# A change to a kernel

A Trainium2 kernel in raw Bass. Each change is traced through the code before it is run; then its result is given, and at the end why.

## The inputs

From the reference program:

~~~python
kernel_name = 'mk_seq_preln_d1_jaxref_r8_418462'
_drawn_inputs = setup_inputs
def setup_inputs(seed: int=0):
    np.random.seed(seed)
    _w = jnp.asarray
    def _L0_attn_setup():
        import jax, jax.numpy as jnp
        import numpy as np
        key = jax.random.key(seed)
        k1, k2, k3 = jax.random.split(key, 3)
        B, S, D, N = (2, 256, 128, 16)
        H = D // N
        x = jax.random.normal(k1, (B, S, D), dtype=jnp.float32)
        W_qkv = jax.random.normal(k2, (N, D, 3 * H), dtype=jnp.float32) / np.sqrt(D).astype(np.float32)
        W_out = jax.random.normal(k3, (N, H, D), dtype=jnp.float32) / np.sqrt(D).astype(np.float32)
        return {'x': x, 'W_qkv': W_qkv, 'W_out': W_out}
    _L0_attn_in = _L0_attn_setup()
    def _L0_ffn_setup():
        import jax, jax.numpy as jnp
        import numpy as np
        E, K = (8, 2)
        B, S, H, F = (2, 256, 128, 512)
        EPS = 1e-12
        def _expert_ffn(xf, Wi_e, bi_e, Wg_e, bg_e, Wo_e, bo_e, g_e, b_e):
            h = jax.nn.gelu(xf @ Wi_e + bi_e, approximate=False) * jax.nn.sigmoid(xf @ Wg_e + bg_e)
            r = xf + (h @ Wo_e + bo_e)
            mu = jnp.mean(r, axis=-1, keepdims=True)
            var = jnp.mean(jnp.square(r - mu), axis=-1, keepdims=True)
            return (r - mu) * jax.lax.rsqrt(var + EPS) * g_e + b_e
        key = jax.random.key(seed)
        ks = jax.random.split(key, 8)
        s = 0.02
        return {'x': jax.random.normal(ks[0], (B, S, H), jnp.float32), 'Wr': jax.random.normal(ks[1], (H, E), jnp.float32) * s, 'br': jnp.zeros((E,), jnp.float32), 'Wi': jax.random.normal(ks[2], (E, H, F), jnp.float32) * s, 'bi': jnp.zeros((E, F), jnp.float32), 'Wg': jax.random.normal(ks[3], (E, H, F), jnp.float32) * s, 'bg': jnp.zeros((E, F), jnp.float32), 'Wo': jax.random.normal(ks[4], (E, F, H), jnp.float32) * s, 'bo': jnp.zeros((E, H), jnp.float32), 'gamma': jnp.ones((E, H), jnp.float32), 'beta': jnp.zeros((E, H), jnp.float32)}
    _L0_ffn_in = _L0_ffn_setup()
    _d = {'L0_attn_x': _L0_attn_in['x'], 'L0_attn_W_qkv': _L0_attn_in['W_qkv'], 'L0_attn_W_out': _L0_attn_in['W_out'], 'L0_ffn_Wr': _L0_ffn_in['Wr'], 'L0_ffn_br': _L0_ffn_in['br'], 'L0_ffn_Wi': _L0_ffn_in['Wi'], 'L0_ffn_bi': _L0_ffn_in['bi'], 'L0_ffn_Wg': _L0_ffn_in['Wg'], 'L0_ffn_bg': _L0_ffn_in['bg'], 'L0_ffn_Wo': _L0_ffn_in['Wo'], 'L0_ffn_bo': _L0_ffn_in['bo'], 'L0_ffn_gamma': _L0_ffn_in['gamma'], 'L0_ffn_beta': _L0_ffn_in['beta']}
    _x0 = _d['L0_attn_x']
    _d['L0_attn_x'] = jax.random.normal(jax.random.fold_in(jax.random.key(seed), 1), (16, 512, 128), dtype=_x0.dtype)
    del _x0
    return _d
def setup_inputs(seed=0):
    import zlib
    import numpy as np
    out = dict(_drawn_inputs(seed))
    spreads = {'L0_ffn_br': (0.0, 0.1),
     'L0_ffn_bi': (0.0, 0.8),
     'L0_ffn_bg': (0.0, 0.8),
     'L0_ffn_bo': (0.0, 0.34),
     'L0_ffn_gamma': (1.0, 0.2),
     'L0_ffn_beta': (0.0, 0.1)}
    factors = {'L0_ffn_Wi': 5.908, 'L0_ffn_Wg': 8.0, 'L0_ffn_Wo': 5.387}
    for name, (base, spread) in spreads.items():
        noise = np.random.default_rng([zlib.crc32(name.encode()), seed]).standard_normal(out[name].shape)
        drawn = base * np.exp(spread * noise) if base else spread * noise
        out[name] = jnp.asarray(drawn.astype(out[name].dtype))
    for name, factor in factors.items():
        out[name] = (out[name] * factor).astype(out[name].dtype)
    return out
~~~

## The kernel

This version passes the check below. Parts that the changes do not touch are left out, as marked.

~~~python
import concourse.bass as bass
from concourse import mybir
from contextlib import ExitStack
def attention_and_routed_experts(nc, x, w_qkv, w_out, wr, br, wi, bi, wg, bg, wo, bo, gamma, beta, out,
                                 BATCHES=16):
    F32, F32R, BF16, I32 = mybir.dt.float32, mybir.dt.float32r, mybir.dt.bfloat16, mybir.dt.int32
    ALU, ACT, AX = mybir.AluOpType, mybir.ActivationFunctionType, mybir.AxisListType
    B, S, D = x.shape
    NH, _, HD3 = w_qkv.shape
    HD = HD3 // 3
    E, _, F = wi.shape
    P = 128
    NT = S // P
    G = 4
    NG = NH // G
# ... lines 16 to 21 left out
    with ctx:
        part = ctx
        def sb(name, shape, dt=F32):
            return part.enter_context(nc.sbuf_tensor(name, shape, dt))
# ... lines 26 to 29 left out
        x1_d = nc.dram_tensor("x1_scratch", (BATCHES * S, D), F32).ap()
        xn2_d = nc.dram_tensor("xn2_scratch", (BATCHES * S, D), F32).ap()
# ... lines 32 to 47 left out
        logits = sb("logits", [P, BATCHES * NT, E])
# ... lines 49 to 60 left out
        q_stack = sb("q_stack", [P, NG, S], F32R)
        k_stack = sb("k_stack", [P, NG, S], F32R)
# ... lines 63 to 89 left out
        x1_done = sem("x1_done")
# ... lines 91 to 95 left out
        q_stacked = [sem(f"q_stacked{g}") for g in range(NG)]
        k_stacked = [sem(f"k_stacked{g}") for g in range(NG)]
# ... lines 98 to 106 left out
        pv_read = sem("pv_read")
# ... lines 108 to 112 left out
        x1_stored = sem("x1_stored")
        xn2_stored = sem("xn2_stored")
# ... lines 115 to 119 left out
        def use(name, b):
            if isinstance(b, int) and b < 0:
                return HEAD.index(name) + 1
            order = MISC_LAST if isinstance(b, int) and b == BATCHES - 1 else MISC
# ... lines 124 to 139 left out
        def items(phase):
            a, bg_, pvg, _, order = phase
            for kind, k in order:
                if kind == "A" and a is None or kind in ("B", "mT") and bg_ is None \
                        or kind in ("PV", "OT") and pvg is None:
                    continue
                yield kind, k
        def passes(eng, body, n):
            if n > 1:
                with eng.Fori(0, n - 1) as b:
                    body(b, False)
            body(n - 1, True)
        def wait_apart(eng, sem_, value):
            if not isinstance(value, int):
                value = eng.to_reg(value)
                eng.wait_ge(consts, 1)
            eng.wait_ge(sem_, value)
        block = attention.enter_context(nc.Block())
        @block.sync
        def _(sp):
            qkv_v = w_qkv.rearrange("n d h -> d n h")
            for w, c in ((wq, 0), (wk, 1), (wv, 2)):
                sp.dma_start(w[:, :].rearrange("d (n h) -> d n h", h=HD),
                             qkv_v[:, :, c * HD:(c + 1) * HD]).then_inc(w_loaded, 16)
            sp.dma_start(wout[:, :], w_out.rearrange("n h d -> (n h) d")).then_inc(w_loaded, 16)
            sp.dma_start(wr_sb[:, :], wr).then_inc(w_loaded, 16)
            sp.dma_start(br_bc[:, :], br.rearrange("(a e) -> a e", a=1).broadcast_to([P, E])).then_inc(w_loaded, 16)
            def load_x(nb):
                if not (isinstance(nb, int) and nb == 0):
                    wait_apart(sp, ln1_done, nb)
                sp.dma_start(x_in[:, :, :], x[nb, :, :].rearrange("(i p) d -> p i d", p=P)).then_inc(x_loaded, 16)
            def stack(nb, first):
                for g in range(NG):
                    if g == 0:
                        wait_apart(sp, hi_done, 2 * nb + 2)
                        wait_apart(sp, lo_done, 2 * nb + 2)
                    if not first:
                        wait_apart(sp, st_written, (nb - 1) * (NG * NB_) + NB_ * (g + 1))
                        wait_apart(sp, kpad_done, (nb - 1) * NH + G * (g + 1))
                    sp.dma_start(q_stack[MROW:P, g, :].bitcast(F32), zeros[MROW:P, :]).then_inc(q_stacked[g], 16)
                    for c in range(TERMS):
                        rows = slice(32 * c, 32 * c + 32)
                        src = slice(32 * g, 32 * g + 32)
# ... lines 183 to 196 stand in the diff
            sp.wait_ge(consts, 1)
# ... lines 198 to 205 stand in the diff
            def c_(ins):
                nonlocal n
                n += 1
                ins.then_inc(const_a, 1)
                pool.wait_ge(const_a, n)
            c_(pool.memset(ident[:, :], 0.0))
            c_(pool.affine_select(out=ident[:, :], in_=ident[:, :], compare_op=ALU.not_equal, fill=1.0, base=0,
                                  pattern=[[-1, P]], channel_multiplier=1))
            c_(pool.tensor_copy(identb[:, :], ident[:, :]))
            c_(pool.memset(maskneg[:, :], 0.0))
            c_(pool.affine_select(out=maskneg[:, :], in_=maskneg[:, :], compare_op=ALU.is_ge, fill=MASK, base=0,
                                  pattern=[[-1, P]], channel_multiplier=1))
            c_(pool.memset(fold[:, :], 0.0))
            for half in (0, -P // 2):
                c_(pool.affine_select(out=fold[:, :], in_=fold[:, :], compare_op=ALU.not_equal, fill=1.0, base=half,
                                      pattern=[[-1, P // 2]], channel_multiplier=1))
            c_(pool.memset(ones_col[:, :], 1.0))
            c_(pool.memset(rowmask[:, :], 1.0))
            for c in range(TERMS):
                part = rowmask[32 * c:32 * c + 32, :]
                c_(pool.affine_select(out=part, in_=part, compare_op=ALU.is_ge, fill=0.0, base=0,
                                      pattern=[[-HD, G]], channel_multiplier=1))
# ... lines 228 to 241 left out
            def causal_zeros(b, g):
                for j in range(G):
                    wait_apart(pool, exp_done, b * (NG * NB_) + NB_ * g + 3 * (j + 1))
# ... lines 245 to 260 left out
            passes(pool, body, BATCHES)
        @block.tensor
        def _(pe):
# ... lines 264 to 282 left out
            def a_step(nb, g, s):
                i, pair = s // 2, s % 2
                n = nb * (NG * NA) + NA * g + s
# ... lines 286 to 289 left out
                if not (isinstance(nb, int) and nb == 0 and g == 0 and s < 2):
                    pe.wait_ge(sa_read, n - 1)
                width = max(2 * P, P * (i + 1))
                for h in range(2):
                    nc.tensor.matmul(sa[:, s % 2, h, 0:width], q_stack[:, g, i * P:(i + 1) * P],
                                     k_pad[:, G * g + 2 * pair + h, 0:width], start=True, stop=True)
                    last = nc.tensor.matmul(sa[:, s % 2, h, i * P:(i + 1) * P], identb[:, :], maskneg[:, :],
                                            start=False, stop=True, skip_group_check=True)
                last.then_inc(sa_written, 1)
            def b_step(b, g, t):
                j, part = t // 3, t % 3
                n = b * (NG * NB_) + NB_ * g + t
                if t == 0:
                    pe.wait_ge(act_sb, b * NG + g + 1)
                if g > 0 or t >= 2:
                    pe.wait_ge(exp_done, n - 1)
                h = G * g + j
                buf = st[:, t % 2, :]
                if part == 0:
                    mm = [(0, 0, 512)]
                elif part == 1:
                    mm = [(1, 0, 384)]
                else:
                    mm = [(3, 0, 256), (2, 256, 256)]
                for kk, at, w in mm:
                    last = nc.tensor.matmul(buf[:, at:at + w], k_pad[:, h, kk * P:(kk + 1) * P],
                                            q_stack[:, g, S - w:S], start=True, stop=True)
                last.then_inc(st_written, 1)
            def pv_part(b, g, kk):
# ... lines 319 to 326 stand in the diff
                                            probs[:, g % 2, j, PT_OFF[kk]:PT_OFF[kk] + w],
                                            start=(kk == 0), stop=True, skip_group_check=True)
                if kk == NT - 1:
                    last.then_inc(pv_written, 1)
            def body(b, last_pass):
                for phase in phases(last_pass):
                    a, bg_, pvg, with_prep, _ = phase
                    if with_prep:
                        prep(b)
                    for kind, k in items(phase):
                        if kind == "A":
                            a_step(b + 1 if a == 0 else b, a, k)
                        elif kind == "mT":
                            misc_free(f"mT{bg_}", b)
                            pe.wait_ge(sa_read, b * (NG * NA) + NA * (bg_ + 1))
                            for i in range(NT):
                                last = nc.tensor.transpose(misc[0:MROW + G, i * P:(i + 1) * P],
                                                           neg_max[:, bg_ % 2, i, :], ident[:, :])
                            last.then_inc(misc_written, 1)
                        elif kind == "B":
                            b_step(b, bg_, k)
                        elif kind == "PV":
                            pv_part(b, pvg, k)
                        elif kind == "V":
# ... lines 351 to 357 stand in the diff
                            last.then_inc(misc_written, 1)
                        elif kind == "RT":
                            misc_free("RT", b)
                            pe.wait_ge(om_done, (b + 1) * NG)
                            for h in range(HD):
                                last = nc.tensor.matmul(misc[:, h * (P // 2):(h + 1) * (P // 2)],
                                                        o_masked[:, h, :, :, :].rearrange("p n i c -> p (n i c)"),
                                                        fold[:, :], start=True, stop=True)
                            last.then_inc(misc_written, 1)
                        elif kind == "R2":
                            misc_free("R2", b)
                            for i in range(NT):
                                last = nc.tensor.transpose(misc[:, i * P:(i + 1) * P], attn_T[:, i * P:(i + 1) * P],
                                                           ident[:, :])
                            last.then_inc(misc_written, 1)
                        elif kind == "XT":
                            misc_free("XT", b)
                            pe.wait_ge(ln2_done, b + 1)
                            for i in range(NT):
                                last = nc.tensor.transpose(misc[:, i * P:(i + 1) * P], xn2[:, i, :], ident[:, :])
                            last.then_inc(misc_written, 1)
                        elif kind == "LG":
                            misc_free("LG", b)
# ... lines 381 to 390 left out
            passes(pe, body, BATCHES)
        @block.scalar
        def _(act):
            act.wait_ge(consts, 1)
            def copy_misc(name, b, out_, in_, scale=1.0, extra=None):
                act.wait_ge(misc_written, use(name, b))
                ins = nc.scalar.activation(out_, in_, ACT.Copy, scale=scale)
                ins.then_inc(misc_read, 1)
                return ins
            def hi_part(name, b, out_, scale):
                act.wait_ge(misc_written, use(name, b))
                nc.scalar.activation(out_, misc[:, :], ACT.Copy, scale=scale).then_inc(hi_done, 1)
            def prep(b):
                copy_misc("xnT", b, xnT[:, :], misc[:, :])
                for c in range(NG):
                    if not (isinstance(b, int) and b < 0):
                        act.wait_ge(q_stacked[c], 16 * (TERMS + 1) * (b + 1))
                        act.wait_ge(k_stacked[c], 16 * TERMS * (b + 1))
                hi_part("Q", b, q_hi[:, :], SCALE)
                hi_part("K", b, k_hi[:, :], 1.0)
            def values(b):
                act.wait_ge(misc_written, use("V", b))
                if not (isinstance(b, int) and b < 0):
                    act.wait_ge(pv_written, (b + 1) * NG)
                nc.scalar.activation(v_aug[:, :, :, 0:HD],
                                     misc[:, :].rearrange("p (i n h) -> p i n h", i=NT, h=HD),
# ... lines 417 to 422 stand in the diff
                for phase in phases(last_pass):
                    a, bg_, pvg, with_prep, _ = phase
                    if with_prep:
                        prep(b)
                    for kind, k in items(phase):
                        if kind == "mT":
                            act.wait_ge(misc_written, use(f"mT{bg_}", b))
                            nc.scalar.activation(q_stack[MROW:MROW + G, bg_, :], misc[MROW:MROW + G, :],
                                                 ACT.Copy).then_inc(act_sb, 1)
                            act.wait_ge(act_sb, b * NG + bg_ + 1)
                            act.sem_inc(misc_read, 1)
                        elif kind == "B":
                            j, part = k // 3, k % 3
                            n = b * (NG * NB_) + NB_ * bg_ + k + 1
                            act.wait_ge(st_written, n)
                            if k == 0 and bg_ >= 2:
                                act.wait_ge(pv_written, b * NG + bg_ - 1)
                            lo, w, at = ((0, 512, 0), (512, 384, 0), (896, 384, 128))[part]
                            nc.scalar.activation(probs[:, bg_ % 2, j, lo:lo + w], st[:, k % 2, at:at + w],
                                                 ACT.Exp).then_inc(exp_done, 1)
                        elif kind == "PV" and k == NT - 1:
                            act.wait_ge(pv_written, b * NG + pvg + 1)
                            if pvg > 0:
                                act.wait_ge(misc_written, use(f"OT{pvg - 1}", b))
                            nc.scalar.activation(pv_sb[:, :], pv[:, :], ACT.Copy).then_inc(pv_read, 1)
# ... lines 448 to 456 left out
            passes(act, body, BATCHES)
        @block.vector
        def _(dve):
# ... lines 460 to 462 left out
            BEFORE, PER_PASS = 2, 2 + NG + 2
            done = [0]
            def link(ins, b, apart=False):
                done[0] += 1
                ins.then_inc(dve_chain, 1)
                if isinstance(b, int) and b < 0:
# ... lines 469 to 473 left out
            def layernorm(src, dst, st_, mv_, rs_, b, var_done, rstd_done, batch, ready):
# ... lines 475 to 482 left out
                for i in range(NT):
                    last = nc.vector.tensor_scalar(dst[:, i, :], src[:, i, :], mv_[:, i, 0:1], rs_[:, i:i + 1],
                                                   ALU.subtract, ALU.mult)
                last.then_inc(ready, 1)
            def prep(b):
                dve.wait_ge(x_loaded, 16 * (b + 2))
                layernorm(x_in, xn, stats, mv, rstd, b, var1_done, rstd1_done, b + 1, ln1_done)
                for c in range(NG):
                    if not (isinstance(b, int) and b < 0):
                        dve.wait_ge(q_stacked[c], 16 * (TERMS + 1) * (b + 1))
                        dve.wait_ge(k_stacked[c], 16 * TERMS * (b + 1))
                for name, hi, lo, scale, k in (("Q", q_hi, q_lo, SCALE, 1), ("K", k_hi, k_lo, 1.0, 2)):
                    dve.wait_ge(hi_done, 2 * (b + 1) + k)
                    nc.vector.scalar_tensor_tensor(lo[:, :], misc[:, :], scale, hi[:, :].bitcast(F32),
                                                   ALU.mult, ALU.subtract).then_inc(lo_done, 1)
                    dve.wait_ge(lo_done, 2 * (b + 1) + k)
                    dve.sem_inc(misc_read, 1)
            def pad_keys(nb, g, first):
                dve.wait_ge(k_stacked[g], 16 * TERMS * (nb + 1))
                if not first:
                    dve.wait_ge(st_written, (nb - 1) * (NG * NB_) + NB_ * (g + 1))
                for j in range(G):
                    nc.vector.tensor_scalar(k_pad[:, G * g + j, :], k_stack[:, g, :].bitcast(F32), rowmask[:, j:j + 1],
                                       None, ALU.mult).then_inc(kpad_done, 1)
            def reduce_step(nb, g, s):
                i, pair = s // 2, s % 2
                n = nb * (NG * NA) + NA * g + s + 1
# ... lines 510 to 519 left out
            def body(b, last_pass):
                done[0] = 0
                k_ = [0]
                for phase in phases(last_pass):
                    a, bg_, pvg, with_prep, _ = phase
# ... lines 525 to 530 left out
                    if pvg == 3 and not last_pass:
                        pad_keys(b + 1, 1, False)
                    for kind, k in items(phase):
                        if kind == "A":
                            nb = b + 1 if a == 0 else b
                            if k == 0:
                                if a >= 2:
                                    dve.wait_ge(misc_written, use(f"mT{a - 2}", b))
                                elif a == 0:
                                    dve.wait_ge(misc_written, use("mT2", b))
                            reduce_step(nb, a, k)
                        elif kind == "OT":
                            dve.wait_ge(misc_written, use(f"OT{pvg}", b))
                            ot = misc[:, :].rearrange("p (i j c) -> p i j c", i=NT, j=G)
                            link(nc.vector.reciprocal(rden[:, :, :], ot[:, :, :, HD]), b)
                            if pvg == 0 and (not isinstance(b, int) or b > 0):
                                dve.wait_ge(misc_written, use("RT", b - 1))
                            for c in range(2):
                                half = slice(c * (P // 2), (c + 1) * (P // 2))
                                dst = o_masked[half, :, G * pvg:G * pvg + G, :, c].rearrange("p h j i -> p i j h")
                                last = nc.vector.tensor_tensor(
                                    dst, ot[half, :, :, 0:HD],
                                    rden[half, :, :].unsqueeze(3).broadcast_to([P // 2, NT, G, HD]), ALU.mult)
                            last.then_inc(om_done, 1)
                            dve.wait_ge(om_done, b * NG + pvg + 1)
                            dve.sem_inc(misc_read, 1)
                        elif kind == "R2":
# ... lines 558 to 568 stand in the diff
                            dve.wait_ge(misc_written, use("LG", b))
                            nc.vector.tensor_tensor(logits[:, bass.ds(b * NT, NT), :],
                                                    misc[:, 0:NT * E].rearrange("p (i e) -> p i e", i=NT),
                                                    br_bc[:, :].unsqueeze(1).broadcast_to([P, NT, E]),
                                                    ALU.add).then_inc(logits_done, 1)
                            dve.wait_ge(logits_done, b + 1)
                            dve.sem_inc(misc_read, 1)
                assert last_pass or done[0] == PER_PASS, done
            passes(dve, body, BATCHES)
        attention.close()
        part = ctx
        TT = BATCHES * NT
        NTOK = TT * P
        UNROLL = 8
# ... lines 583 to 588 stand in the diff
        wo_sb = sb("wo_sb", [P, E * FC * D])
        stage = sb("stage", [P, 4, F])
        b_all = sb("b_all", [P, F])
        b_rest = sb("b_rest", [P, F])
        b_part = sb("b_part", [P, 3, F], BF16)
        b_stack = sb("b_stack", [P, F], BF16)
        b_sel = sb("b_sel", [P, 2 * E * P], BF16)
        bo_bc = sb("bo_bc", [P, E * D])
        gamma_bc = sb("gamma_bc", [P, E * D])
        beta_bc = sb("beta_bc", [P, E * D])
        upper = sb("upper", [P, P], BF16)
        onesb = sb("onesb", [P, P], BF16)
        iota_e = sb("iota_e", [P, E])
        iota_p = sb("iota_p", [P, P])
        iota_s = sb("iota_s", [P, TILES])
        iota_t = sb("iota_t", [P, TT])
        value = sb("value", [P, TT, 2])
        slot_id = sb("slot_id", [P, TILES])
# ... lines 607 to 614 stand in the diff
        iota_i = sb("iota_i", [P, max(2 * TT, TILES, P)], I32)
        shifted = sb("shifted", [P, TT, E])
        ex = sb("ex", [P, TT, E])
        pr = sb("pr", [P, TT, E])
        pr2 = sb("pr2", [P, TT, E])
        tmp = sb("tmp", [P, TT, E])
        oh = [sb(f"oh{c}", [P, TT, E]) for c in range(2)]
        chosen = sb("chosen", [P, TT, E], BF16)
        mx = sb("mx", [P, TT])
        sm = sb("sm", [P, TT])
        pm = sb("pm", [P, TT, 2])
        first = sb("first", [P, TT])
        tot = sb("tot", [P, E, TT])
        cum = sb("cum", [P, E, TT])
        cmp_ = sb("cmp_", [P, E, TT])
        one_t = sb("one_t", [P, E * TT])
        slot = sb("slot", [P, E, TT])
        count = sb("count", [P, E])
        start = sb("start", [P, E])
        ntile = sb("ntile", [P, E])
        tend = sb("tend", [P, E])
        base = sb("base", [P, E])
        slot2 = sb("slot2", [P, TT, 2])
        slot_i = sb("slot_i", [P, TT, 2], I32)
        part_i = sb("part_i", [P, TT, 2], I32)
        cmp_s = sb("cmp_s", [P, TILES, E])
        exp_f = sb("exp_f", [P, TILES])
        tab_f = sb("tab_f", [P, 3, TILES])
        tab_i = sb("tab_i", [P, TILES], I32)
        counts_ps = pb("counts_ps", [P, 2, TT * E])
        table_ps = pb("table_ps", [P, TILES])
# ... lines 646 to 658 left out
        onehot_done = sem("onehot_done")
        onehot_used = sem("onehot_used")
# ... lines 661 to 664 left out
        def _(sp):
            for k in range(2 * E):
                m, e = k // E, k % E
                if k >= 4:
                    sp.wait_ge(w_lo_done, k - 3)
                sp.dma_start(stage[:, k % 4, :], (wi, wg)[m][e, :, :]).then_inc(stage_loaded[k % 4], 16)
                if k == 3:
                    sp.wait_ge(bias_done, 1)
                    for c in range(3):
                        sp.dma_start(b_all[32 * c:32 * c + E, :], bi).then_inc(bias_loaded, 16)
                        sp.dma_start(b_all[32 * c + E:32 * c + 2 * E, :], bg).then_inc(bias_loaded, 16)
            for e in range(E):
                sp.dma_start(wo_sb[:, e * FC * D:(e + 1) * FC * D].rearrange("p (c d) -> p c d", c=FC),
                             wo[e, :, :].rearrange("(c p) d -> p c d", p=P)).then_inc(ffn_loaded, 16)
            for dst, src in ((bo_bc, bo), (gamma_bc, gamma), (beta_bc, beta)):
                sp.dma_start(dst[:, :], src.rearrange("e d -> (e d)").rearrange("(a n) -> a n", a=1)
                             .broadcast_to([P, E * D])).then_inc(ffn_loaded, 16)
            sp.wait_ge(ffn_loaded, 16 * (E + 3))
        @block.gpsimd
        def _(pool):
# ... lines 685 to 690 left out
            def iota(dst, width, step, base_, mult):
                c_(pool.iota(iota_i[:, 0:width], pattern=[[step, width]], base=base_, channel_multiplier=mult))
# ... lines 693 to 700 left out
            iota(iota_p[:, :], P, 1, 0, 0)
            iota(iota_s[:, :], TILES, 1, 0, 0)
            c_(pool.iota(iota_i[:, 0:2 * TT], pattern=[[2 * P, TT], [1, 2]], base=1, channel_multiplier=2))
            c_(pool.tensor_copy(value[:, :, :].rearrange("p t c -> p (t c)"), iota_i[:, 0:2 * TT]))
            iota(slot_id[:, :], TILES, P, 2 * NTOK + 1, 1)
            c_(pool.memset(b_sel[:, :], 0.0))
            for c in range(3):
                rows = b_sel[32 * c:32 * c + 32, :].rearrange("r (m q) -> r m q", q=P)
                c_(pool.affine_select(out=rows, in_=rows, compare_op=ALU.not_equal, fill=1.0, base=0,
                                      pattern=[[-1, 2 * E], [0, P]], channel_multiplier=1))
            c_(pool.memset(b_stack[:, :], 0.0))
            pool.memset(iota_i[:, 0:1], 0).then_inc(r_ready, 1)
        @block.scalar
        def _(act):
            act.wait_ge(shifted_done, 1)
            nc.scalar.activation(ex[:, :, :], shifted[:, :, :], ACT.Exp).then_inc(exp_ready, 1)
            for k in range(2 * E):
                m, e = k // E, k % E
                act.wait_ge(stage_loaded[k % 4], 16 * (k // 4 + 1))
                nc.scalar.activation(w_hi[m][:, e * F:(e + 1) * F], stage[:, k % 4, :],
                                     ACT.Copy).then_inc(w_hi_done, 1)
        @block.tensor
        def _(pe):
            pe.wait_ge(r_ready, 1)
            pe.wait_ge(chosen_done, 1)
            rhs = chosen[:, :, :].rearrange("p t e -> p (t e)")
            nc.tensor.matmul(counts_ps[:, 0, :], upper[:, :], rhs, start=True, stop=True)
# ... lines 728 to 737 stand in the diff
        def _(dve):
            V = nc.vector
            n = 0
            def link(ins):
                nonlocal n
                n += 1
                ins.then_inc(r_chain, 1)
                dve.wait_ge(r_chain, n)
            def low_part(k):
                m, e = k // E, k % E
                dve.wait_ge(w_hi_done, k + 1)
                V.tensor_tensor(w_lo[m][:, e * F:(e + 1) * F], stage[:, k % 4, :],
                                w_hi[m][:, e * F:(e + 1) * F].bitcast(F32), ALU.subtract).then_inc(w_lo_done, 1)
            def over_e(ap):
                return ap.unsqueeze(2).broadcast_to([P, TT, E])
            ie = iota_e[:, :].unsqueeze(1).broadcast_to([P, TT, E])
            V.memset(b_all[:, :], 0.0).then_inc(bias_done, 1)
            link(V.tensor_reduce(mx[:, :], logits[:, :, :], AX.X, ALU.max))
            V.tensor_tensor(shifted[:, :, :], logits[:, :, :], over_e(mx[:, :]), ALU.subtract).then_inc(shifted_done, 1)
            dve.wait_ge(r_ready, 1)
            dve.wait_ge(exp_ready, 1)
            link(V.tensor_reduce(sm[:, :], ex[:, :, :], AX.X, ALU.add))
            link(V.reciprocal(sm[:, :], sm[:, :]))
            link(V.tensor_tensor(pr[:, :, :], ex[:, :, :], over_e(sm[:, :]), ALU.mult))
            src = pr
            for c in range(2):
                link(V.tensor_reduce(pm[:, :, c], src[:, :, :], AX.X, ALU.max))
                link(V.tensor_tensor(tmp[:, :, :], src[:, :, :], over_e(pm[:, :, c]), ALU.is_lt))
                link(V.scalar_tensor_tensor(tmp[:, :, :], tmp[:, :, :], BIG, ie, ALU.mult, ALU.add))
                link(V.tensor_reduce(first[:, :], tmp[:, :, :], AX.X, ALU.min))
                link(V.tensor_tensor(oh[c][:, :, :], ie, over_e(first[:, :]), ALU.is_equal))
                if c == 0:
                    link(V.scalar_tensor_tensor(pr2[:, :, :], oh[0][:, :, :], -2.0, pr[:, :, :], ALU.mult, ALU.add))
# ... lines 771 to 774 left out
            V.tensor_tensor(weight[:, :, :], pm[:, :, :], sm[:, :].unsqueeze(2).broadcast_to([P, TT, 2]), ALU.mult)
# ... lines 776 to 780 left out
            link(V.tensor_tensor_scan(cum[:, :, :].rearrange(flat), one_t[:, :], tot[:, :, :].rearrange(flat), 0.0,
                                      ALU.mult, ALU.add))
# ... lines 783 to 785 left out
            link(V.tensor_tensor(cmp_[:, :, :], count[:, :].unsqueeze(2).broadcast_to([P, E, TT]),
                                 iota_t[:, :].unsqueeze(1).broadcast_to([P, E, TT]), ALU.is_gt))
            link(V.tensor_reduce(ntile[:, :], cmp_[:, :, :], AX.X, ALU.add))
            link(V.tensor_tensor_scan(tend[:, :], one_t[:, 0:E], ntile[:, :], 0.0, ALU.mult, ALU.add))
            link(V.tensor_tensor(base[:, :], tend[:, :], ntile[:, :], ALU.subtract))
            link(V.scalar_tensor_tensor(base[:, :], base[:, :], float(P), start[:, :], ALU.mult, ALU.subtract))
            link(V.tensor_tensor(slot[:, :, :], cum[:, :, :], tot[:, :, :], ALU.subtract))
            link(V.tensor_tensor(slot[:, :, :], slot[:, :, :], base[:, :].unsqueeze(2).broadcast_to([P, E, TT]),
                                 ALU.add))
            link(V.tensor_tensor(slot[:, :, :], slot[:, :, :], within, ALU.add))
            for c in range(2):
                link(V.tensor_tensor(tmp[:, :, :], oh[c][:, :, :], slot[:, :, :].rearrange("p e t -> p t e"), ALU.mult))
                link(V.tensor_reduce(slot2[:, :, c], tmp[:, :, :], AX.X, ALU.add))
            link(V.tensor_copy(slot_i[:, :, :], slot2[:, :, :]))
            link(V.tensor_single_scalar(part_i[:, :, :], slot_i[:, :, :], P - 1, ALU.bitwise_and))
            link(V.tensor_copy(row_f[:, :], part_i[:, :, :].rearrange("p t c -> p (t c)")))
            link(V.tensor_single_scalar(part_i[:, :, :], slot_i[:, :, :], P.bit_length() - 1, ALU.logical_shift_right))
            link(V.tensor_copy(tile_f[:, :], part_i[:, :, :].rearrange("p t c -> p (t c)")))
            link(V.tensor_tensor(cmp_s[:, :, :], iota_s[:, :].unsqueeze(2).broadcast_to([P, TILES, E]),
                                 tend[:, :].unsqueeze(1).broadcast_to([P, TILES, E]), ALU.is_ge))
            link(V.tensor_reduce(exp_f[:, :], cmp_s[:, :, :], AX.X, ALU.add))
            link(V.tensor_scalar(exp_f[:, :], exp_f[:, :], float(E - 1), None, ALU.min))
            link(V.tensor_copy(expert[:, :], exp_f[:, :]))
# ... lines 809 to 822 stand in the diff
            link(V.tensor_copy(b_part[:, 0, :], b_all[:, :]))
            link(V.tensor_tensor(b_rest[:, :], b_all[:, :], b_part[:, 0, :], ALU.subtract))
            link(V.tensor_copy(b_part[:, 1, :], b_rest[:, :]))
            link(V.tensor_tensor(b_all[:, :], b_rest[:, :], b_part[:, 1, :], ALU.subtract))
# ... lines 827 to 833 stand in the diff
            link(V.tensor_scalar(tab_f[:, 0, :], tab_f[:, 0, :], 1.0, None, ALU.subtract))
            link(V.tensor_tensor(tab_f[:, 1, :], tab_f[:, 0, :], tab_f[:, 1, :], ALU.add))
            link(V.tensor_copy(table[:, :, 1], tab_f[:, 1, :]))
            link(V.tensor_scalar(tab_f[:, 2, :], tab_f[:, 0, :], 0.0, None, ALU.max))
            link(V.tensor_copy(tab_i[:, :], tab_f[:, 2, :]))
            V.tensor_single_scalar(table[:, :, 0], tab_i[:, :], 1, ALU.logical_shift_right).then_inc(table_done, 1)
            dve.wait_ge(table_done, 1)
        route.close()
        part = ctx
        NX, NR = 8, 4
        idx = sb("idx", [P, NX, 2], I32)
        xg = sb("xg", [P, NX, D])
        xg_hi = sb("xg_hi", [P, 2, P], F32R)
        xg_lo = sb("xg_lo", [P, 2, P], F32R)
        gelu = sb("gelu", [P, 2, F])
        gate = sb("gate", [P, 2, F])
        hid = sb("hid", [P, 2, F])
        hidT = sb("hidT", [P, 2, F])
        xb = sb("xb", [P, 2, D])
        res = sb("res", [P, NR, D])
        st6 = sb("st6", [P, 2, 6])
        mean_var = sb("mean_var", [P, NR, 2])
        inv_dev = sb("inv_dev", [P, NR])
# ... lines 857 to 877 left out
        def rounds(s, u, n):
            return 16 * (s // n + 1) if isinstance(s, int) else (s - u % n) * (16 // n) + 16
        def stages(eng, stage_fns):
            most = max(lag for lag, _ in stage_fns)
            def step(s, u):
                for lag, fn in stage_fns:
                    if isinstance(s, int) and not 0 <= s - lag < TILES:
# ... lines 885 to 890 left out
            full = TILES // UNROLL - (1 if peel_last else 0)
            if full > 1:
                with eng.Fori(1, full) as k:
                    for u in range(UNROLL):
                        step(k * UNROLL + u, u)
            for s in range(max(full, 1) * UNROLL, TILES + most):
                step(s, s % UNROLL)
        @block.gpsimd
        def _(pool):
            def gather(s, u):
                if not (isinstance(s, int) and s < NX):
                    pool.wait_ge(res_done, s - (NX - 1))
                    pool.wait_ge(scattered[u % NR], rounds(s, u, NR) - 32)
                pool.tensor_copy(idx[:, u, :], table[:, bass.ds(s, 1), :].rearrange("p a c -> p (a c)"))\
                    .then_inc(idx_done, 1)
                wait_apart(pool, idx_done, s + 1)
                pool.indirect_dma_start(xg[:, u, :], None, xn2_d[0:NTOK, :],
                                        bass.IndirectOffsetOnAxis(idx[:, u, 0:1], 0)).then_inc(gathered[u], 16)
# ... lines 909 to 913 left out
            def scatter(s, u):
                wait_apart(pool, z_done, s + 1)
                pool.indirect_dma_start(y2_d, bass.IndirectOffsetOnAxis(idx[:, u, 1:2], 0), z[:, u % NR, :], None)\
                    .then_inc(scattered[u % NR], 16)
            stages(pool, [(3, deviation), (4, scatter), (-3, gather)])
            for r in range(NR):
                pool.wait_ge(scattered[r], 16 * (TILES // NR))
        @block.tensor
        def _(pe):
            def transpose_x(s, u):
                pe.wait_ge(gathered[u], rounds(s, u, NX))
                if not (isinstance(s, int) and s < 1):
                    pe.wait_ge(xlo_done, s)
                nc.tensor.transpose(xt_ps[:, :], xg[:, u, :], ident[:, :]).then_inc(xt_written, 1)
            def up(s, u):
                b2 = u % 2
                e = nc.tensor.value_load(expert[0:1, bass.ds(s, 1)], min_val=0, max_val=E - 1)
                pe.wait_ge(xlo_done, s + 1)
                pe.wait_ge(xhi_done, s + 1)
                if not (isinstance(s, int) and s < 2):
                    pe.wait_ge(gate_done, s - 1)
                for m, dst in ((0, up_i), (1, up_g)):
                    nc.tensor.matmul(dst[:, b2, :], b_sel[:, bass.ds(e * P + m * E * P, P)], b_stack[:, :],
                                     start=True, stop=False)
                    hi = w_hi[m][:, bass.ds(e * F, F)]
                    lo = w_lo[m][:, bass.ds(e * F, F)]
# ... lines 940 to 943 left out
            def down(s, u):
                e = nc.tensor.value_load(expert[0:1, bass.ds(s, 1)], min_val=0, max_val=E - 1)
                pe.wait_ge(hidT_done, s + 1)
                if not (isinstance(s, int) and s < 1):
                    pe.wait_ge(res_done, s)
                for c in range(FC):
                    last = nc.tensor.matmul(y_ps[:, :], hidT[:, u % 2, c * P:(c + 1) * P],
                                            wo_sb[:, bass.ds(e * (FC * D) + c * D, D)],
                                            start=(c == 0), stop=(c == FC - 1))
                last.then_inc(y_written, 1)
            def transpose_h(s, u):
                pe.wait_ge(hid_done, s + 1)
                if not (isinstance(s, int) and s < 1):
# ... lines 957 to 963 left out
        def _(act):
            def activations(s, u):
                act.wait_ge(up_written, s + 1)
                if not (isinstance(s, int) and s < 2):
# ... lines 968 to 971 left out
            def evacuate_h(s, u):
                act.wait_ge(ht_written, s + 1)
                if not (isinstance(s, int) and s < 2):
                    act.wait_ge(y_written, s - 1)
                nc.scalar.activation(hidT[:, u % 2, :], ht_ps[:, :], ACT.Copy, scale=0.5).then_inc(hidT_done, 1)
            def high_x(s, u):
                act.wait_ge(xt_written, s + 1)
                if not (isinstance(s, int) and s < 2):
# ... lines 980 to 983 left out
        def _(dve):
            V = nc.vector
            def product(s, u):
                dve.wait_ge(gelu_done, s + 1)
                dve.wait_ge(gate_done, s + 1)
                if not (isinstance(s, int) and s < 2):
                    dve.wait_ge(ht_written, s - 1)
                V.scalar_tensor_tensor(hid[:, u % 2, :], gate[:, u % 2, :], 1.0, gelu[:, u % 2, :], ALU.add,
                                       ALU.mult).then_inc(hid_done, 1)
            def low_x(s, u):
                dve.wait_ge(xhi_done, s + 1)
                if not (isinstance(s, int) and s < 2):
# ... lines 996 to 998 left out
            def add_bias(s, u):
                e = nc.vector.value_load(expert[0:1, bass.ds(s, 1)], min_val=0, max_val=E - 1)
                dve.wait_ge(gathered[u], rounds(s, u, NX))
                V.tensor_tensor(xb[:, u % 2, :], xg[:, u, :], bo_bc[:, bass.ds(e * D, D)], ALU.add)\
# ... lines 1003 to 1017 left out
            def normalise(s, u):
                r = u % NR
                dve.wait_ge(dev_done, s + 1)
                if not (isinstance(s, int) and s < NR):
                    dve.wait_ge(scattered[r], rounds(s, u, NR) - 16)
                V.tensor_scalar(z[:, r, :], res[:, r, :], mean_var[:, r, 0:1], inv_dev[:, r:r + 1], ALU.subtract,
                                ALU.mult).then_inc(z_chain, 1)
            def scale(s, u):
                e_of[0] = nc.vector.value_load(expert[0:1, bass.ds(s, 1)], min_val=0, max_val=E - 1)
                dve.wait_ge(z_chain, 2 * s + 1)
                V.tensor_tensor(z[:, u % NR, :], z[:, u % NR, :], gamma_bc[:, bass.ds(e_of[0] * D, D)],
                                ALU.mult).then_inc(z_chain, 1)
            def shift(s, u):
                dve.wait_ge(z_chain, 2 * s + 2)
                V.tensor_tensor(z[:, u % NR, :], z[:, u % NR, :], beta_bc[:, bass.ds(e_of[0] * D, D)],
# ... lines 1033 to 1040 left out
        def _(sp):
            x1_v = x1_d.rearrange("(g i p) d -> g p i d", p=P, i=NT)
            y2_v = y2_d[0:2 * NTOK, :].rearrange("(g i p c) d -> g p i (c d)", p=P, i=NT, c=2)
            def load(g, u):
                sp.dma_start(y1[:, u, :, :], x1_v[g, :, :, :]).then_inc(comb_loaded[u], 16)
                sp.dma_start(y2[:, u, :, :], y2_v[g, :, :, :]).then_inc(comb_loaded[u], 16)
            out_v = out.rearrange("b (i p) d -> b p i d", p=P)
            def store(g, u):
                sp.wait_ge(comb_done, g + 1)
                sp.dma_start(out_v[g, :, :, :], acc[:, u, :, :]).then_inc(out_stored[u], 16)
# ... lines 1051 to 1056 left out
            for u in range(2):
                sp.wait_ge(out_stored[u], 16 * (GROUPS // 2))
        @block2.vector
        def _(dve):
            V = nc.vector
            for g in range(GROUPS):
# ... lines 1063 to 1066 left out
                for i in range(NT):
                    t = g * NT + i
                    last = V.scalar_tensor_tensor(acc[:, u, i, :], y2[:, u, i, 0:D], weight[:, t, 0:1],
                                                  y1[:, u, i, :], ALU.mult, ALU.add)
                last.then_inc(c_chain, 1)
                dve.wait_ge(c_chain, g + 1)
                for i in range(NT):
                    t = g * NT + i
                    last = V.scalar_tensor_tensor(acc[:, u, i, :], y2[:, u, i, D:2 * D], weight[:, t, 1:2],
                                                  acc[:, u, i, :], ALU.mult, ALU.add)
# ... lines 1077 to 1095 left out
~~~

## The check

Each version is built for the chip and then run in the instruction-level simulator with its race detector on. The run must end, and the outputs must be finite and agree with the reference within bounds. A version can fail by a data race, a semaphore race, a deadlock, NaN or inf, wrong values, a read of memory that it has not written, or a refusal by the build. The simulator fills memory that was never written with NaN and refuses most reads of bytes that still belong to an earlier tile.

## Change 1, to the kernel above

~~~diff
--- before.py
+++ after.py
@@ -183,14 +183,14 @@
                         sp.dma_start(q_stack[rows, g, :].bitcast(F32), (q_hi, q_lo, q_hi)[c][src, :].bitcast(F32)).then_inc(q_stacked[g], 16)
                         sp.dma_start(k_stack[rows, g, :].bitcast(F32), (k_hi, k_hi, k_lo)[c][src, :].bitcast(F32)).then_inc(k_stacked[g], 16)
             def body(b, last):
-                wait_apart(sp, x1_done, b)
+                wait_apart(sp, x1_done, b + 1)
                 sp.dma_start(x_res[:, :, :], x[b, :, :].rearrange("(i p) d -> p i d", p=P)).then_inc(xres_loaded, 16)
                 if not last:
                     load_x(b + 1)
                     stack(b + 1, False)
                 rows = x1_d.rearrange("(b i p) d -> b p i d", p=P, i=NT)
                 rows2 = xn2_d.rearrange("(b i p) d -> b p i d", p=P, i=NT)
-                wait_apart(sp, x1_done, b + 1)
+                wait_apart(sp, x1_done, b + 2)
                 sp.dma_start(rows[b, :, :, :], x1[:, :, :]).then_inc(x1_stored, 16)
                 wait_apart(sp, ln2_done, b + 1)
                 sp.dma_start(rows2[b, :, :, :], xn2[:, :, :]).then_inc(xn2_stored, 16)
@@ -198,8 +198,8 @@
             load_x(0)
             stack(0, True)
             passes(sp, body, BATCHES)
-            sp.wait_ge(x1_stored, 16 * BATCHES)
-            sp.wait_ge(xn2_stored, 16 * BATCHES)
+            sp.wait_ge(x1_stored, 16 * BATCHES + 1)
+            sp.wait_ge(xn2_stored, 16 * BATCHES + 1)
         @block.gpsimd
         def _(pool):
             n = 0
@@ -319,8 +319,7 @@
                 if kk == 0:
                     pe.wait_ge(masked, b * (NG * NB_) + NB_ * (g + 1))
                     pe.wait_ge(vaug_done, b + 1)
-                    if not (isinstance(b, int) and b == 0 and g == 0):
-                        pe.wait_ge(pv_read, b * NG + g)
+                    pe.wait_ge(pv_read, b * NG + g + 1)
                 for j in range(G):
                     w = S - kk * P
                     last = nc.tensor.matmul(pv[32 * j:32 * j + 32, kk * P:S], v_aug[:, kk, G * g + j, :],
@@ -351,7 +350,7 @@
                             values(b)
                         elif kind == "OT":
                             misc_free(f"OT{pvg}", b)
-                            pe.wait_ge(pv_read, b * NG + pvg + 1)
+                            pe.wait_ge(pv_read, b * NG + pvg + 2)
                             for i in range(NT):
                                 last = nc.tensor.transpose(misc[:, i * P:(i + 1) * P], pv_sb[:, i * P:(i + 1) * P],
                                                            ident[:, :])
@@ -417,6 +416,10 @@
                                      ACT.Copy).then_inc(vaug_done, 1)
                 act.wait_ge(vaug_done, b + 2)
                 act.sem_inc(misc_read, 1)
+            act.sem_inc(pv_read, 1)
+            act.sem_inc(x1_done, 1)
+            act.sem_inc(x1_stored, 1)
+            act.sem_inc(xn2_stored, 1)
             prep(-1)
             values(-1)
             def body(b, last_pass):
@@ -558,11 +561,11 @@
                             dve.wait_ge(misc_written, use("R2", b))
                             dve.wait_ge(xres_loaded, 16 * (b + 1))
                             if not isinstance(b, int) or b > 0:
-                                dve.wait_ge(x1_stored, 16 * b)
-                                dve.wait_ge(xn2_stored, 16 * b)
+                                dve.wait_ge(x1_stored, 16 * b + 1)
+                                dve.wait_ge(xn2_stored, 16 * b + 1)
                             nc.vector.tensor_tensor(x1[:, :, :], misc[:, :].rearrange("p (i d) -> p i d", i=NT),
                                                     x_res[:, :, :], ALU.add).then_inc(x1_done, 1)
-                            dve.wait_ge(x1_done, b + 1)
+                            dve.wait_ge(x1_done, b + 2)
                             dve.sem_inc(misc_read, 1)
                             layernorm(x1, xn2, stats2, mv2, rstd2, b, var2_done, rstd2_done, b, ln2_done)
                         elif kind == "LG":
@@ -583,6 +586,7 @@
         TILES = -(-(2 * TT + E - 1) // UNROLL) * UNROLL
         FC = F // P
         BIG = 2.0 * E
+        OH = 4
         y2_d = nc.dram_tensor("y2_scratch", (2 * NTOK + TILES * P, D), F32).ap()
         w_hi = [sb(n, [P, E * F], F32R) for n in ("wi_hi", "wg_hi")]
         w_lo = [sb(n, [P, E * F], F32R) for n in ("wi_lo", "wg_lo")]
@@ -607,8 +611,8 @@
         weight = sb("weight", [P, TT, 2])
         row_f = sb("row_f", [P, TT * 2])
         tile_f = sb("tile_f", [P, TT * 2])
-        one_r = sb("one_r", [P, 2, P])
-        one_s = sb("one_s", [P, 2, TILES])
+        one_r = sb("one_r", [P, OH, P])
+        one_s = sb("one_s", [P, OH, TILES])
         table = sb("table", [P, TILES, 2], I32)
         expert = sb("expert", [P, TILES], I32)
         route = part = ExitStack()
@@ -728,10 +732,10 @@
             nc.tensor.matmul(counts_ps[:, 1, :], onesb[:, :], rhs, start=True, stop=True).then_inc(counts_done, 1)
             pe.wait_ge(table_zero, 1)
             nc.tensor.matmul(table_ps[:, :], one_r[:, 0, :], one_s[:, 0, :], start=True, stop=True)\
-                .then_inc(onehot_used, 1)
-            with pe.Fori(0, TT) as t:
-                for c in range(2):
-                    pe.wait_ge(onehot_done, 2 * t + (c + 1))
+                .then_inc(onehot_used, OH + 1)
+            with pe.Fori(0, 2 * TT // OH) as t:
+                for c in range(OH):
+                    pe.wait_ge(onehot_done, OH * t + (c + 1))
                     nc.tensor.matmul(table_ps[:, :], one_r[:, c, :], one_s[:, c, :], start=False, stop=True,
                                      skip_group_check=True).then_inc(onehot_used, 1)
         @block.vector
@@ -809,14 +813,13 @@
             link(V.memset(one_r[:, 0, :], 0.0))
             V.memset(one_s[:, 0, :], 0.0).then_inc(table_zero, 1)
             vals = value[:, :, :].rearrange("p t c -> p (t c)")
-            dve.wait_ge(onehot_used, 1)
-            with dve.Fori(0, TT) as t:
-                for c in range(2):
-                    dve.wait_ge(onehot_used, 2 * t + c)
-                    V.tensor_scalar(one_r[:, c, :], iota_p[:, :], row_f[:, bass.ds(2 * t + c, 1)], None,
+            with dve.Fori(0, 2 * TT // OH) as t:
+                for c in range(OH):
+                    dve.wait_ge(onehot_used, OH * t + c + 1)
+                    V.tensor_scalar(one_r[:, c, :], iota_p[:, :], row_f[:, bass.ds(OH * t + c, 1)], None,
                                     ALU.is_equal)
-                    V.tensor_scalar(one_s[:, c, :], iota_s[:, :], tile_f[:, bass.ds(2 * t + c, 1)],
-                                    vals[:, bass.ds(2 * t + c, 1)], ALU.is_equal, ALU.mult).then_inc(onehot_done, 1)
+                    V.tensor_scalar(one_s[:, c, :], iota_s[:, :], tile_f[:, bass.ds(OH * t + c, 1)],
+                                    vals[:, bass.ds(OH * t + c, 1)], ALU.is_equal, ALU.mult).then_inc(onehot_done, 1)
             for k in range(2 * E):
                 low_part(k)
             dve.wait_ge(bias_loaded, 16 * 6)
@@ -827,7 +830,7 @@
             link(V.tensor_copy(b_part[:, 2, :], b_all[:, :]))
             for c in range(3):
                 V.tensor_copy(b_stack[32 * c:32 * c + 2 * E, :], b_part[32 * c:32 * c + 2 * E, c, :])
-            dve.wait_ge(onehot_used, 2 * TT + 1)
+            dve.wait_ge(onehot_used, 2 * TT + OH + 1)
             link(V.tensor_copy(tab_f[:, 0, :], table_ps[:, :]))
             link(V.tensor_scalar(tab_f[:, 1, :], tab_f[:, 0, :], 0.5, None, ALU.is_lt))
             link(V.tensor_tensor(tab_f[:, 1, :], tab_f[:, 1, :], slot_id[:, :], ALU.mult))
~~~

### Trace

1. The diff, in order.
 - Sync body: waits on `x1_done` go from b to b+1 and from b+1 to b+2.
 - Sync tail: `x1_stored` and `xn2_stored` go to 16*BATCHES+1.
 - `pv_part`: the wait on `pv_read` loses its guard and becomes b*NG+g+1.
 - "OT" on tensor: `pv_read` goes to b*NG+pvg+2.
 - Scalar: four `sem_inc` by 1, before `prep(-1)`.
 - "R2" on vector: `x1_stored`, `xn2_stored` and `x1_done` waits rise by 1.
 - New name `OH = 4`; `one_r` and `one_s` grow from 2 to 4 buffers.
 - Tensor routing block: the first `onehot_used` increment becomes OH+1; the loop becomes 32 trips of 4.
 - Vector routing block: the lone wait on `onehot_used` goes; the waits become OH*t+c+1; column indices become OH*t+c.
 - Vector: the final wait becomes 2*TT+OH+1.

2. `x1_done`. Scalar adds 1, vector adds 1 per pass. Sync, pass 0, waits for 1. Could vector's own increment meet it instead of scalar's? Vector's first one follows `dve.wait_ge(xres_loaded, 16 * (b + 1))`, and that DMA is issued after sync's wait. So only scalar can meet it. Pass 1: sync waits for 2 = 1 + one x1 written. Pass 15: 16, then 17 before the store. Vector's own wait b+2 reads 2 at pass 0. Counts agree.

3. `x1_stored` and `xn2_stored` now mix a +1 from scalar with DMA increments of 16. The Trainium skill (DMA: Bandwidth & Descriptors) advises a dedicated semaphore, zero at the first DMA use, waited for at multiples of 16, because partial counts say nothing about landed bytes. Does 16b+1 admit a partial count? For b = 1 the value 17 needs the scalar 1 and all 16 of the first store; the second store is issued only after vector's next `x1_done`, behind this wait. For b = 0 the wait for 1 sits before the x1 write that lets the first store be issued, so the scalar +1 alone meets it. The end, 257 = 16*16+1, needs everything. By value the waits are exact; the advice is departed from, which leaves a small risk of a complaint and no early pass.

4. Order of scalar's +1 against the first store's increments: the four `sem_inc` precede `prep(-1)`, whose `hi_part` feeds `hi_done`, which sync's `stack(0, True)` and vector's `prep` wait for. The x1 result lies far behind those. Ordered. They also stand after `act.wait_ge(consts, 1)`, and nothing printed before that waits for them, so there is no cycle.

5. `pv_read` starts at 1 and gains 1 for each `pv_sb` evacuation. PV(0,0) waits for 1: no evacuation needed. PV(0,1) waits for 2: one evacuation, the overwrite of `pv` is safe. PV(15,3) waits for 64: 63 evacuations. OT(0,0) waits for 2: the first evacuation. OT(15,3) waits for 65. All right.

6. Shapes. S = 512 gives NT = 4, TT = 64. `TILES` = -(-135//8)*8 = 136. 2*TT//OH = 32 trips of 4 = 128 columns, the full width of `row_f`, `tile_f` and `vals`; the last index is 4*31+3 = 127. `one_r` grows by 1024 bytes and `one_s` by 1088 per partition: small growth. The new buffers 1 to 3 are written by vector before `onehot_done` lets the tensor engine read them. Buffer 0 is written by the memsets, as before.

7. `onehot_done`: vector adds 1 per pair; the tensor engine waits for OH*t+c+1. Trip 0: 1 to 4; trip 16: 65 to 68; trip 31: 125 to 128. Exact. The `one_r` write precedes the `one_s` write that increments, on the same in-order engine, as in the version with two buffers.

8. `onehot_used`. The zero matmul does `.then_inc(onehot_used, OH + 1)`, so the value becomes 5. Matmul (t,c) then brings it to 5+4t+c+1. Vector trip 0 waits for 1, 2, 3, 4: all met once the zero matmul is complete, which covers the first overwrite of buffer 0. The removed lone wait is subsumed by that.

9. Does trip 1 wait for the reader of trip 0? Buffer 0 was read by matmul (0,0), whose completion makes the value 6. Vector at t=1, c=0 waits for `OH * t + c + 1` = 5. The zero matmul alone gave 5. So the wait passes with matmul (0,0) possibly not started or still reading `one_r[:, 0, :]` and `one_s[:, 0, :]`. At c=3 the reader's completion makes 9, and the wait is for 8. Middle trip, t=16, c=0: the reader (15,0) leaves 5+60+1 = 66, the wait is 65. Last, t=31, c=3: reader (30,3) leaves 5+120+4 = 129, the wait is 128. Every reuse is one short.

10. Cross-check with the older code: start 1, matmul (0,0) gives 2, and vector at t=1, c=0 waited for 2t+c = 2. That was exact. The new sum needs 4t+c+2, or a start value of OH; the code has 4t+c+1 with a start of 5.

11. Is there another ordering? Vector's only other printed sync inside the loop is the `onehot_done` increment, which orders tensor reads after vector writes, not vector writes after reads. The engines are independent processors by the Trainium skill's overview, ordered only by semaphores. Nothing closes it: vector's write to buffer 0 at trip 1 is unordered with the matmul's read of trip 0.

12. The final wait: 2*64+4+1 = 133 = 5+128. It covers all accumulation before `table_ps` is read. An increment of 5 on a matmul departs from the skill's steps of 1 for compute semaphores; whether the builder refuses it, the Trainium skill does not say outright.

13. Weighing: the attention rebasing is consistent. The one-hot ring lets the vector engine overwrite a buffer one matmul too early from trip 1 onward, on every trip, with no other edge. Wrong table values are possible on some schedules, but the unordered pair exists on all of them, so the race is expected to be reported first. The lesser alternatives are a refusal of the increment of 5 and an objection to the mixed DMA semaphores.

Verdict before the run: it fails with a data race (chance of passing: 6 in 100).

### Result

The version failed with a data race.

~~~text
RaceCondition: Single-core race (core 0)
WRITE(one_r) without proper synchronization with prior op READ(one_r) which is PE instruction #5093, but this WRITE is only synchronized with PE instructions through #5092.
Prior Instruction I-2732 :  PE Matmult wait:S[onehot_done]>=R[PE_tmp_2729] out=[dt.float32@table_ps_set:[[136, 128], [1, 136]]] in=[dt.float32@one_s_set:[[544, 128], [1, 136]], dt.float32@one_r_set:[[512, 128], [1, 128]]] start_tensor_calc=False stop_tensor_calc=True tile_size=(128, 128) tile_position=(0, 0)  update:S[onehot_used]++1
Current Instruction I-2855 : DVE TensorScalarPtr out=[dt.float32@one_r_set:[[512, 128], [1, 128]]] in=[dt.float32@iota_p_set:[[128, 128], [1, 128]], dt.float32@row_f_set:R[DVE_tmp_2858][[128, 128], [1, 1]]] op0=AluOpType.is_equal reverse0=False op1=AluOpType.bypass reverse1=False apply_transpose=False is_tensor_scalar_addr=False is_scalar_tensor_tensor=False is_tensor_tensor_scan=False negate_second_output=False 
~~~

## Trying a fix

Step 9 found it: the vector write of `one_r` is synchronized through PE #5092, while the `one_r` reader is #5093, exactly one matmul short. `OH * t + c + 1` must become `OH * t + c + 2`, which fits the start of 5 and the final 133.

~~~diff
--- before.py
+++ after.py
@@ -816,5 +816,5 @@
             with dve.Fori(0, 2 * TT // OH) as t:
                 for c in range(OH):
-                    dve.wait_ge(onehot_used, OH * t + c + 1)
+                    dve.wait_ge(onehot_used, OH * t + c + 2)
                     V.tensor_scalar(one_r[:, c, :], iota_p[:, :], row_f[:, bass.ds(OH * t + c, 1)], None,
                                     ALU.is_equal)
~~~

Trip 0 waits for 2 to 5, all met by the zero matmul's 5, so nothing deadlocks. Trip 1, c=0 waits for 6, which needs matmul (0,0); trip 31, c=3 waits for 129, which needs (30,3). Later increments come from the same engine in order, and no buffer size or final count moves. The mixed DMA semaphores raised no complaint before this point; a fault in the later expert stages could still be hidden, but the change touches nothing there. Chance of passing: 91 in 100.

The patched version passed the check.

The run confirms that the one-line patch cures the race: from trip 1 on, each wait now needs exactly the last reader of its buffer. It adds no more order than that and gives up nothing of the change; the four-buffer ring stays. The patched version was not run on a chip. The other hunks passed only together, so none is proven alone. Another place to mend is the first increment: `OH`, with a final wait of `2 * TT + OH`; that version was not run.

## Why change 1 failed

The rule comes from the code's semaphore arithmetic: vector may rewrite a buffer of the one-hot ring only after the matmul that last read it has counted on `onehot_used`. Before the change the wait in the loop counted exactly that matmul from trip 1 on, and nothing else ordered those rewrites after the reads.

A chip can be harmed: a late matmul may read the next one-hot row and corrupt the table.

The trace in hindsight. The trace's forecast was right. Step 9 decided it, and its later pairs recount too: 65 against 66, 128 against 129. Of step 10's two remedies, the patched version uses the larger wait.

Step 6 slips in calling buffers 1 to 3 new: `one_r` and `one_s` had two buffers before, so only buffers 2 and 3 are new. The order it states holds for all three.

Step 12's doubt, whether the increment of 5 on a matmul is refused, is settled for this build: the patched version keeps it and passed. Step 3's doubt about mixing +1 with DMA increments is settled for this check, since the patched version keeps those lines; its simulator pass proves nothing about a chip. The attention counts in steps 2 to 5 stand in the patched version unchanged.

To carry over. When a ring of buffers is deepened or its release semaphore's starting value is rebased, compute for the reuse of a slot the count that the slot's last reader leaves, and check that the writer's wait needs at least that count and that the count it needs can be reached before the write.
